# Reordered first-iteration setup work on the vector and tensor engines: weight sums, degrees, low-word flag, first relation tiles and gate-weight waits

A Trainium2 kernel in raw Bass, reviewed for correctness before it was run.

## The reference

~~~python
import numpy as np
import jax
import jax.numpy as jnp
def _softmax(x, axis=-1):
    return jax.nn.softmax(x, axis=axis)
def _gelu(x):
    return jax.nn.gelu(x, approximate=True)
def _silu(x):
    return jax.nn.silu(x)
def _sigmoid(x):
    return jax.nn.sigmoid(x)
def _layernorm(x, axis=-1, eps=1e-05):
    m = jnp.mean(x, axis=axis, keepdims=True)
    v = jnp.var(x, axis=axis, keepdims=True)
    return (x - m) / jnp.sqrt(v + eps)
def _scatter_add(tgt, idx, src, axis=0):
    return tgt.at[idx].add(src)
def _segment_sum(src, seg, n):
    return jax.ops.segment_sum(src, seg, n)
kernel_name = 'mk_adj_resnorm_d4_adj_r2_f75899'
def setup_inputs(seed: int=0):
    np.random.seed(seed)
    _w = jnp.asarray
    def _rec_inputs():
        import jax
        import jax.numpy as jnp
        _gk = jax.random.key(seed)
        x = 7.22e-05 + 1 * jax.random.normal(jax.random.fold_in(_gk, 1), (16, 512, 256), jnp.float32)
        _a = jax.random.bernoulli(jax.random.fold_in(_gk, 2), 0.03125, (512, 512))
        _af = _a.astype(jnp.float32)
        adj = _af
        return (x, adj)
    x, adj = _rec_inputs()
    def _L0_gnn_setup():
        import jax, jax.numpy as jnp
        import numpy as np
        B, N, D = (8, 1024, 256)
        key = jax.random.key(seed)
        k1, k2, k3, k4, k5 = jax.random.split(key, 5)
        neuron_states = jax.random.normal(k1, (B, N, D), dtype=jnp.float32)
        adjacency = jax.random.randint(k2, (N, N), 0, 2).astype(jnp.float32)
        scale = 1.0 / np.sqrt(D)
        Wq = jax.random.normal(k3, (D, D), dtype=jnp.float32) * scale
        Wk = jax.random.normal(k4, (D, D), dtype=jnp.float32) * scale
        Wv = jax.random.normal(k5, (D, D), dtype=jnp.float32) * scale
        return {'neuron_states': neuron_states, 'adjacency': adjacency, 'Wq': Wq, 'Wk': Wk, 'Wv': Wv}
    _L0_gnn_all = _L0_gnn_setup()
    _L0_gnn_in = {k: v for k, v in _L0_gnn_all.items() if k in ('Wq', 'Wk', 'Wv')}
    del _L0_gnn_all
    def _L1_gnn_setup():
        import jax, jax.numpy as jnp
        import numpy as np
        B, N, F_IN, F_OUT = (16, 1024, 256, 256)
        key = jax.random.key(seed)
        k1, k2, k3 = jax.random.split(key, 3)
        x = jax.random.normal(k1, (B, N, F_IN), dtype=jnp.float32)
        adj = jax.random.uniform(k2, (N, N), dtype=jnp.float32)
        bound = np.sqrt(6.0 / F_OUT)
        weight = jax.random.uniform(k3, (F_IN, F_OUT), dtype=jnp.float32, minval=-bound, maxval=bound)
        bias = jnp.zeros((F_OUT,), dtype=jnp.float32)
        return {'x': x, 'adj': adj, 'weight': weight, 'bias': bias}
    _L1_gnn_all = _L1_gnn_setup()
    _L1_gnn_in = {k: v for k, v in _L1_gnn_all.items() if k in ('weight', 'bias')}
    del _L1_gnn_all
    def _L2_gnn_setup():
        import jax, jax.numpy as jnp
        import numpy as np
        B, N, D, T = (64, 128, 256, 3)
        def _lin(v, W, b):
            return jnp.einsum('...i,oi->...o', v, W) + b
        key = jax.random.key(seed)
        ks = jax.random.split(key, 12)
        s2 = 1.0 / np.sqrt(2 * D)
        s1 = 1.0 / np.sqrt(D)
        return {'x': jax.random.normal(ks[0], (B, N, D), jnp.float32), 'in_mat': jax.random.uniform(ks[1], (N, N), jnp.float32) / N, 'out_mat': jax.random.uniform(ks[2], (N, N), jnp.float32) / N, 'w3_w': jax.random.normal(ks[3], (D, 2 * D), jnp.float32) * s2, 'w3_b': jnp.zeros((D,), jnp.float32), 'u3_w': jax.random.normal(ks[4], (D, D), jnp.float32) * s1, 'u3_b': jnp.zeros((D,), jnp.float32), 'w4_w': jax.random.normal(ks[5], (D, 2 * D), jnp.float32) * s2, 'w4_b': jnp.zeros((D,), jnp.float32), 'w5_w': jax.random.normal(ks[6], (D, 2 * D), jnp.float32) * s2, 'w5_b': jnp.zeros((D,), jnp.float32), 'u5_w': jax.random.normal(ks[7], (D, D), jnp.float32) * s1, 'u5_b': jnp.zeros((D,), jnp.float32)}
    _L2_gnn_all = _L2_gnn_setup()
    _L2_gnn_in = {k: v for k, v in _L2_gnn_all.items() if k in ('w3_w', 'w3_b', 'u3_w', 'u3_b', 'w4_w', 'w4_b', 'w5_w', 'w5_b', 'u5_w', 'u5_b')}
    del _L2_gnn_all
    def _L3_gnn_setup():
        import jax, jax.numpy as jnp
        import numpy as np
        B, N, D, H = (4, 1024, 256, 8)
        HD = D // H
        key = jax.random.key(seed)
        ks = jax.random.split(key, 10)
        x = jax.random.normal(ks[0], (B, N, D), dtype=jnp.float32)
        adj = (jax.random.uniform(ks[1], (N, N)) < 0.1).astype(jnp.float32)
        s = 1.0 / np.sqrt(D)
        Wq = jax.random.normal(ks[2], (D, D), dtype=jnp.float32) * s
        Wk = jax.random.normal(ks[3], (D, D), dtype=jnp.float32) * s
        Wv = jax.random.normal(ks[4], (D, D), dtype=jnp.float32) * s
        Wo = jax.random.normal(ks[5], (D, D), dtype=jnp.float32) * s
        bq = jnp.zeros((D,), jnp.float32)
        bk = jnp.zeros((D,), jnp.float32)
        bv = jnp.zeros((D,), jnp.float32)
        bo = jnp.zeros((D,), jnp.float32)
        return {'x': x, 'adj': adj, 'Wq': Wq, 'bq': bq, 'Wk': Wk, 'bk': bk, 'Wv': Wv, 'bv': bv, 'Wo': Wo, 'bo': bo}
    _L3_gnn_all = _L3_gnn_setup()
    _L3_gnn_in = {k: v for k, v in _L3_gnn_all.items() if k in ('Wq', 'bq', 'Wk', 'bk', 'Wv', 'bv', 'Wo', 'bo')}
    del _L3_gnn_all
    return {'x': x, 'adj': adj, 'L0_gnn_Wq': _L0_gnn_in['Wq'], 'L0_gnn_Wk': _L0_gnn_in['Wk'], 'L0_gnn_Wv': _L0_gnn_in['Wv'], 'L1_gnn_weight': _L1_gnn_in['weight'], 'L1_gnn_bias': _L1_gnn_in['bias'], 'L2_gnn_w3_w': _L2_gnn_in['w3_w'], 'L2_gnn_w3_b': _L2_gnn_in['w3_b'], 'L2_gnn_u3_w': _L2_gnn_in['u3_w'], 'L2_gnn_u3_b': _L2_gnn_in['u3_b'], 'L2_gnn_w4_w': _L2_gnn_in['w4_w'], 'L2_gnn_w4_b': _L2_gnn_in['w4_b'], 'L2_gnn_w5_w': _L2_gnn_in['w5_w'], 'L2_gnn_w5_b': _L2_gnn_in['w5_b'], 'L2_gnn_u5_w': _L2_gnn_in['u5_w'], 'L2_gnn_u5_b': _L2_gnn_in['u5_b'], 'L3_gnn_Wq': _L3_gnn_in['Wq'], 'L3_gnn_bq': _L3_gnn_in['bq'], 'L3_gnn_Wk': _L3_gnn_in['Wk'], 'L3_gnn_bk': _L3_gnn_in['bk'], 'L3_gnn_Wv': _L3_gnn_in['Wv'], 'L3_gnn_bv': _L3_gnn_in['bv'], 'L3_gnn_Wo': _L3_gnn_in['Wo'], 'L3_gnn_bo': _L3_gnn_in['bo']}
def reference(x, adj, L0_gnn_Wq, L0_gnn_Wk, L0_gnn_Wv, L1_gnn_weight, L1_gnn_bias, L2_gnn_w3_w, L2_gnn_w3_b, L2_gnn_u3_w, L2_gnn_u3_b, L2_gnn_w4_w, L2_gnn_w4_b, L2_gnn_w5_w, L2_gnn_w5_b, L2_gnn_u5_w, L2_gnn_u5_b, L3_gnn_Wq, L3_gnn_bq, L3_gnn_Wk, L3_gnn_bk, L3_gnn_Wv, L3_gnn_bv, L3_gnn_Wo, L3_gnn_bo):
    import jax
    import jax.numpy as jnp
    def _L0_gnn_ref(neuron_states, adjacency, Wq, Wk, Wv):
        import jax, jax.numpy as jnp
        import numpy as np
        B, N, D = (8, 1024, 256)
        q = jnp.einsum('bnd,ed->bne', neuron_states, Wq)
        k = jnp.einsum('bnd,ed->bne', neuron_states, Wk)
        v = jnp.einsum('bnd,ed->bne', neuron_states, Wv)
        rel = jnp.einsum('bnd,bmd->bnm', q, k)
        rel = adjacency.T[None, :, :] * rel
        rel = rel / jnp.linalg.norm(rel, axis=2, keepdims=True)
        return jnp.einsum('bnm,bmd->bnd', rel, v)
    def _L1_gnn_ref(x, adj, weight, bias):
        import jax, jax.numpy as jnp
        import numpy as np
        B, N, F_IN, F_OUT = (16, 1024, 256, 256)
        deg = adj.sum(axis=1)
        deg_inv_sqrt = jnp.where(deg > 0, jax.lax.rsqrt(deg), 0.0)
        norm_adj = adj * deg_inv_sqrt[:, None] * deg_inv_sqrt[None, :]
        support = jnp.einsum('bni,io->bno', x, weight)
        output = jnp.einsum('nm,bmo->bno', norm_adj, support)
        return output + bias
    def _L2_gnn_ref(x, in_mat, out_mat, w3_w, w3_b, u3_w, u3_b, w4_w, w4_b, w5_w, w5_b, u5_w, u5_b):
        import jax, jax.numpy as jnp
        import numpy as np
        B, N, D, T = (64, 128, 256, 3)
        def _lin(v, W, b):
            return jnp.einsum('...i,oi->...o', v, W) + b
        h = x
        for _ in range(T):
            a_in = jnp.einsum('nm,bmd->bnd', in_mat, h)
            a_out = jnp.einsum('nm,bmd->bnd', out_mat, h)
            av = jnp.concatenate([a_in, a_out], axis=-1)
            z = jax.nn.sigmoid(_lin(av, w3_w, w3_b) + _lin(h, u3_w, u3_b))
            r = jax.nn.sigmoid(_lin(av, w4_w, w4_b) + _lin(h, u3_w, u3_b))
            hv = jnp.tanh(_lin(av, w5_w, w5_b) + _lin(r * h, u5_w, u5_b))
            h = (1.0 - z) * h + z * hv
        return h
    def _L3_gnn_ref(x, adj, Wq, bq, Wk, bk, Wv, bv, Wo, bo):
        import jax, jax.numpy as jnp
        import numpy as np
        B, N, D, H = (4, 1024, 256, 8)
        HD = D // H
        b, n, d = x.shape
        q = (x @ Wq + bq).reshape(b, n, H, HD)
        k = (x @ Wk + bk).reshape(b, n, H, HD)
        v = (x @ Wv + bv).reshape(b, n, H, HD)
        scores = jnp.einsum('bqhd,bkhd->bhqk', q, k) / jnp.sqrt(jnp.float32(HD))
        scores = scores + (1.0 - adj)[None, None, :, :] * -1000000000.0
        attn = jax.nn.softmax(scores, axis=-1)
        out = jnp.einsum('bhqk,bkhd->bqhd', attn, v).reshape(b, n, d)
        return out @ Wo + bo
    x = _layernorm(x + _L0_gnn_ref(x, adj, L0_gnn_Wq, L0_gnn_Wk, L0_gnn_Wv), axis=-1)
    x = _layernorm(x + _L1_gnn_ref(x, adj, L1_gnn_weight, L1_gnn_bias), axis=-1)
    x = _layernorm(x + _L2_gnn_ref(x, adj, adj, L2_gnn_w3_w, L2_gnn_w3_b, L2_gnn_u3_w, L2_gnn_u3_b, L2_gnn_w4_w, L2_gnn_w4_b, L2_gnn_w5_w, L2_gnn_w5_b, L2_gnn_u5_w, L2_gnn_u5_b), axis=-1)
    x = _layernorm(x + _L3_gnn_ref(x, adj, L3_gnn_Wq, L3_gnn_bq, L3_gnn_Wk, L3_gnn_bk, L3_gnn_Wv, L3_gnn_bv, L3_gnn_Wo, L3_gnn_bo), axis=-1)
    return x
_drawn_inputs = setup_inputs
def setup_inputs(seed=0):
    import zlib
    import numpy as np
    out = dict(_drawn_inputs(seed))
    spreads = {'L1_gnn_bias': (0.0, 0.1),
     'L2_gnn_w3_b': (0.0, 0.1),
     'L2_gnn_u3_b': (0.0, 0.267),
     'L2_gnn_w4_b': (0.0, 2.0),
     'L2_gnn_w5_b': (0.0, 0.1),
     'L2_gnn_u5_b': (0.0, 0.1),
     'L3_gnn_bq': (0.0, 0.279),
     'L3_gnn_bk': (0.0, 2.0),
     'L3_gnn_bv': (0.0, 0.1),
     'L3_gnn_bo': (0.0, 0.1)}
    factors = {}
    for name, (base, spread) in spreads.items():
        noise = np.random.default_rng([zlib.crc32(name.encode()), seed]).standard_normal(out[name].shape)
        drawn = base * np.exp(spread * noise) if base else spread * noise
        out[name] = jnp.asarray(drawn.astype(out[name].dtype))
    for name, factor in factors.items():
        out[name] = (out[name] * factor).astype(out[name].dtype)
    return out
~~~

## The kernel before

This version passed the check below.

Parts that the change does not touch are left out, as marked.

~~~python
import numpy as np
from contextlib import ExitStack
import concourse.bass as bass
from concourse import mybir
F32 = mybir.dt.float32
F32R = mybir.dt.float32r
ALU = mybir.AluOpType
ACT = mybir.ActivationFunctionType
AX = mybir.AxisListType
P = 128
STEPS = 3
HEADS = 8
EPS = 1e-5
NEG = 1.0e9
def gnn_stack(nc, x, x_t, adj, wq0, wk0, wv0, w1, b1, w3, bw3, u3, bu3, w4, bw4, w5, bw5, u5, bu5,
              wq, bq, wk, bk, wv, bv, wo, bo, out):
    B, N, D = x.shape
    NT = N // P
    DT = D // P
    HD = D // HEADS
    UNIT = 2 * DT * N
    CHUNKS = 16
    TILES = 2 * CHUNKS
    RING = 8
    SLOTS = 6
# ... lines 26 to 29 left out
    with ExitStack() as ctx:
        def sb(name, shape, dt=F32):
            return ctx.enter_context(nc.sbuf_tensor(name, shape, dt))
        def sem(name):
            return ctx.enter_context(nc.semaphore(name))
# ... lines 35 to 38 left out
        W = {n: sb(f"W_{n}", [P, 2, DT, D], F32R) for n in wnames}
# ... lines 40 to 76 left out
        H, L = 0, 1
        XNS = rview(0, NT, D)
        HTS = rview(1, DT, N)
        AB0 = rview(2, DT, N)
        AB1 = rview(3, DT, N)
        UB, RELH, RELL = HTS, whole(3), whole(5)
        SRC = rview(4, 4, N, units=2)
        OT = rview(4, DT, N)
        STK = rview(6, 2, N, units=2)
        X3T = rview(7, DT, N)
        LONE = rview(0, 2, N)
        SC = fview(0, RING, N)
        X4 = fview(RING * N, NT, D)
        LATER = (RING + 2) * N
        REL = fview(LATER, NT, N)
        hT = fview(LATER, DT, N)
        tr = thv = fview(LATER + DT * N, DT, N)
        XS = fview(LATER + DT * N, NT, D)
        tz = fview(LATER + 2 * DT * N, DT, N)
        XIN = fview(LATER + 2 * DT * N, NT, D)
        XT = fview(LATER + 3 * DT * N, DT, N)
        xg, x3 = xn[:, 0], xn[:, 1]
        ps = ctx.enter_context(nc.psum_tensor("ps", [P, 8, N], F32))
        PT_BANK, O_BANK = 6, 7
        QK_BANK = (6, 7, 1, 7)
        ROOT = (1.0 / 16, 1.0 / 32)
        CHAIN_G, CHAIN_T, CHAIN_O = 4 + 4 + 2 + 8 * STEPS, 4, 4
# ... lines 104 to 110 left out
            return 4 + c if k in (5, 9, 13) else PT_BANK
        adj_in = sem("adj_loaded"); w0_in = sem("layer_0_weights_loaded"); w2_in = sem("layer_2_weights_loaded")
        w3_in = sem("other_weights_loaded"); wv0_in = sem("layer_0_values_loaded"); c_set = sem("setup_dve_chain")
        VIA_PSUM = ["w4", "wd", "w5", "u3", "u5"]
        WT_BANK = [6, 7, 4, 5, 6]
        HALVED = ("w4", "wd", "w5", "u3", "u5")
        G0_BANK, WV0_BANK, ADJ_BANK = 4, 5, (6, 7, 4, 5)
        DIRECT = ["w1", "wk", "wv", "wo", "wq"]
        s_act = sem("setup_act"); s_dve = sem("setup_dve"); s_pe = sem("setup_pe"); s_pool = sem("setup_pool")
        NW, ND = len(VIA_PSUM), len(DIRECT)
        g0_ps, wv0_ps, adjT_ps, flag_ps, wt_ps, crow_ps = 0, 1, 2, 2 + NT, 3 + NT, 3 + NT + NW
        g0_h, wv0_h, adjT_h, lo_sum, w1_h, wt_h, wd_h = 0, 1, 2, 2 + NT, 3 + NT, 4 + NT, 4 + NT + NW
        g0_l, wv0_l, adjT_l, deg, w2_sum, lo_flag, flag = 0, 1, 2, 2 + NT, 3 + NT, 7 + NT, 8 + NT
        wt_l, bv_r, biases = 9 + NT, 9 + NT + NW, 10 + NT + NW
        consts, w1_l, deg_r, wq_s, wd_l, mask_r = 0, 5, 6, 7, 8, 7 + ND
        SSQ_BANK = 7
        W3_LOADS = 4 + 1 + 8 + 2
        x_in = sem("x_loaded"); xt_in = sem("xT_loaded"); out_done = sem("out_stored")
        xT_h = sem("xT_h"); xT_l = sem("xT_l"); xs_h = sem("x_split_h"); xs_l = sem("x_split")
        y_ps = sem("y_ps"); y_h = sem("y_h"); y_l = sem("y_l")
        s_ps = sem("gram_ps"); rel_f = sem("rel_masked"); rel_h = sem("rel_h"); rel_l = sem("rel_l")
        sq_f = sem("rel_squared"); ssq_ps = sem("ssq_ps"); ssq_c = sem("ssq_copied"); rn_r = sem("rnorm_ready")
        sq_s = sem("squares_summed")
        u_ps = sem("u_ps"); u_h = sem("u_h"); u_l = sem("u_l"); o_ps = sem("o_ps")
        ln_m = [sem(f"means_of_norm_{k}") for k in range(2)]
        ln_q = [sem(f"squares_of_norm_{k}") for k in range(2)]
        ln_v = [sem(f"var_of_norm_{k}") for k in range(4)]
        ln_r = [sem(f"rstd_of_norm_{k}") for k in range(4)]
        x1s_f = sem("x1_scaled"); x1s_h = sem("x1s_h"); x1s_l = sem("x1s_l")
        x1_r = sem("x1_ready"); xb_r = sem("x1_plus_bias")
        t_ps = sem("t_ps"); t_h = sem("t_h"); t_l = sem("t_l"); o1_ps = sem("o1_ps")
        x2_r = sem("x2_ready"); hT_ps = sem("hT_ps"); h_c = sem("h_copied")
        hT_h = sem("hT_h"); hT_l = sem("hT_l"); xn_h = sem("hn_h"); xn_l = sem("hn_l")
        a_ps = sem("a_ps"); a_h = sem("a_h"); a_l = sem("a_l")
# ... lines 145 to 240 left out
        def _(gp):
# ... lines 242 to 248 left out
            def xT_lo(b):
                gp.wait_ge(xT_h, b + 1)
                nc.gpsimd.tensor_tensor(HTS[:, L], XT, f32(HTS[:, H]), ALU.subtract).then_inc(xT_l, 1)
            def other_weights():
                nc.gpsimd.tensor_scalar(stq, stq, float(HD) ** -0.5, 1.0, ALU.mult, ALU.mult).then_inc(s_pool, 1)
                for k, name in enumerate(DIRECT[1:]):
                    gp.wait_ge(s_act, wd_h + k + 1)
                    nc.gpsimd.tensor_tensor(W[name][:, L], direct[name], f32(W[name][:, H]),
                                            ALU.subtract).then_inc(s_pool, 1)
                gp.wait_ge(s_pool, wd_l + ND - 1)
                gp.wait_ge(s_pe, crow_ps + 1)
                nc.gpsimd.tensor_scalar(mask[:, :, :], adj_n[:, :, :], -1.0, NEG, ALU.add, ALU.mult).then_inc(s_pool, 1)
            def split_x(i):
# ... lines 262 to 266 left out
                gp.wait_ge(xs_h, i + 1)
                nc.gpsimd.tensor_tensor(XNS[:, L], XIN, f32(XNS[:, H]), ALU.subtract).then_inc(xs_l, 1)
            def rstd_of(k, b):
                for c in range(2):
# ... lines 271 to 283 left out
            def squares(i):
                for c in range(2):
                    gp.wait_ge(sq_f, i * 2 + (c + 1))
                    nc.gpsimd.tensor_tensor(REL[:, 2 * c], REL[:, 2 * c], REL[:, 2 * c + 1], ALU.add).then_inc(sq_s, 1)
                gp.wait_ge(sq_s, i * 3 + 2)
                nc.gpsimd.tensor_tensor(REL[:, 0], REL[:, 0], REL[:, 2], ALU.add).then_inc(sq_s, 1)
            def add_row(x, row, signal):
                for s in range(NT):
                    ins = nc.gpsimd.tensor_tensor(x[:, s], x[:, s], row[:, :], ALU.add)
                ins.then_inc(signal, 1)
            def body(i, t, o):
# ... lines 295 to 308 left out
                if i is not None:
                    split_x(i)
                    squares(i)
                    if i == 0:
                        gp.wait_ge(s_act, w1_h + 1)
                        nc.gpsimd.tensor_tensor(W["w1"][:, L], st1, f32(W["w1"][:, H]), ALU.subtract).then_inc(s_pool, 1)
                    gp.wait_ge(ssq_c, i + 1)
                    nc.gpsimd.tensor_tensor(rnorm[:, :], ssq[:, :], mhalf[:, 0:NT], ALU.pow).then_inc(rn_r, 1)
                    if i == 0:
                        gp.wait_ge(s_dve, deg + 1)
                        nc.gpsimd.tensor_tensor(dtmp[:, 2, :], dtmp[:, 1, :], mhalf[:, 0:NT],
                                                ALU.pow).then_inc(s_pool, 1)
# ... lines 321 to 332 left out
                if t is not None:
                    for k in range(6, 15):
                        if k >= 10 and k < 10 + NT:
                            if k == 10:
# ... lines 337 to 339 left out
                                if isinstance(t, int) and t == 0:
                                    gp.wait_ge(s_dve, biases + 1)
                            ins = nc.gpsimd.tensor_tensor(X4[:, k - 10], x3[:, k - 10], crow[:, :], ALU.add)
                            if k == 9 + NT:
# ... lines 344 to 352 left out
        def _(act):
# ... lines 354 to 375 left out
            def body(i, t, o):
# ... lines 377 to 398 left out
                def rel_hi(c):
                    act.wait_ge(rel_f, i * 2 + (c + 1))
                    copy(RELH[:, half(c)], REL[:, half(c)]).then_inc(rel_h, 1)
                def qk_hi(k):
                    act.wait_ge(qk_ps, t * 4 + (k + 1))
                    if isinstance(t, int) and t == 0:
                        act.wait_ge(s_dve, biases + 1)
                    nc.scalar.activation(SRC[:, 1 - k // 2, 2 * (k % 2)], ps[:, qk_bank(k, i is None)], ACT.Identity,
                                         bias=cols[:, (BQ, BK)[k % 2], k // 2:k // 2 + 1]).then_inc(qk_h, 1)
# ... lines 408 to 442 left out
                if i is not None:
                    for c in range(2):
                        act.wait_ge(rel_l, i * 2 + (c + 1))
                        nc.scalar.activation(REL[:, half(c)], REL[:, half(c)], ACT.Square).then_inc(sq_f, 1)
                    if i == 0:
                        act.wait_ge(s_dve, adjT_l + NT)
                        nc.scalar.activation(pT[:, 0:2], f32(adjT[:, L]), ACT.Abs, accum_out=inexact[:, 0:1]).then_inc(s_act, 1)
                        act.wait_ge(w3_in, 16 * W3_LOADS)
# ... lines 451 to 519 left out
                for j in range(STEPS):
                    Z, D_, A, B_, C, E = [4 * j + k for k in range(2, 8)]
# ... lines 522 to 589 left out
        def _(dve):
            TT, STT, TS = nc.vector.tensor_tensor, nc.vector.scalar_tensor_tensor, nc.vector.tensor_scalar
# ... lines 592 to 597 left out
            dve.wait_ge(xT_h, 1)
            TT(HTS[:, L], XT, f32(HTS[:, H]), ALU.subtract).then_inc(xT_l, 1)
            for name, bank, at in (("g0", G0_BANK, g0_h), ("wv0", WV0_BANK, wv0_h)):
                dve.wait_ge(s_act, at + 1)
                TT(W[name][:, L], ps[:, bank, :].rearrange("p (a b) -> p a b", a=DT), f32(W[name][:, H]),
                   ALU.subtract).then_inc(s_dve, 1)
            def adjacency(s):
                dve.wait_ge(s_act, adjT_h + s + 1)
                TT(adjT[:, L, s], ps[:, ADJ_BANK[s], :], f32(adjT[:, H, s]), ALU.subtract).then_inc(s_dve, 1)
            def degrees():
                prep(nc.vector.reduce_sum(dtmp[:, 0, :], adj_n[:, :, :], AX.X))
                settled()
                TS(dtmp[:, 1, :], dtmp[:, 0, :], 1.2e-38, None, ALU.max).then_inc(s_dve, 1)
            def first_sums():
                dve.wait_ge(w2_in, 16 * 5)
                prep(TT(st4[:, :, 0:D], st4[:, :, 0:D], st4[:, :, D:2 * D], ALU.add))
                prep(TT(st3[:, :, 0:D], st3[:, :, 0:D], st3[:, :, D:2 * D], ALU.add))
            def other_sums():
                settled()
                dve.sem_inc(s_dve, 1)
                TT(st3[:, :, 0:D], st3[:, :, 0:D], st4[:, :, 0:D], ALU.subtract).then_inc(s_dve, 1)
                TT(st5[:, :, 0:D], st5[:, :, 0:D], st5[:, :, D:2 * D], ALU.add).then_inc(s_dve, 1)
                TS(stu5, stu5, 0.5, None, ALU.mult).then_inc(s_dve, 1)
            def flag_and_degrees():
                dve.wait_ge(s_act, lo_sum + 1)
                TS(inexact[:, 1:2], inexact[:, 0:1], 0.0, None, ALU.not_equal).then_inc(s_dve, 1)
                dve.wait_ge(s_pool, deg_r + 1)
                prep(TS(dtmp[:, 0, :], dtmp[:, 0, :], 0.0, None, ALU.is_gt))
                settled()
                prep(TT(dinv[:, :], dtmp[:, 0, :], dtmp[:, 2, :], ALU.mult))
                settled()
            def gate_weights(ks):
                for k in ks:
                    name = VIA_PSUM[k]
                    dve.wait_ge(s_act, wt_h + k + 1)
                    STT(W[name][:, L], ps[:, WT_BANK[k], :].rearrange("p (a b) -> p a b", a=DT),
                        0.5 if name in HALVED else 1.0, f32(W[name][:, H]), ALU.mult, ALU.subtract).then_inc(s_dve, 1)
            def bias_rows():
                for d in range(DT):
                    ins = TS(bvb[:, d, :], ident[:, :], 0.0, cols[:, BV, d:d + 1], ALU.mult, ALU.add)
                ins.then_inc(s_dve, 1)
                prep(TS(cols[:, BQ, :], cols[:, BQ, :], float(HD) ** -0.5, None, ALU.mult))
                prep(TT(cols[:, BZ, :], cols[:, BW3, :], cols[:, BU3, :], ALU.add))
                prep(TT(cols[:, BR, :], cols[:, BW4, :], cols[:, BU3, :], ALU.add))
                prep(TT(cols[:, BH, :], cols[:, BW5, :], cols[:, BU5, :], ALU.add))
                settled()
                prep(TS(cols[:, BZ, :], cols[:, BZ, :], 0.5, None, ALU.mult))
                prep(TS(cols[:, BR, :], cols[:, BR, :], 0.5, None, ALU.mult))
                settled()
            def last_row():
                dve.wait_ge(s_pe, crow_ps + 1)
                TT(crow[:, :], crow[:, :], ps[:, 5, 0:D], ALU.add).then_inc(s_dve, 1)
            def body(i, t, o):
                first = isinstance(i, int) and i == 0
                count = {"g": 0, "t": 0, "o": 0}
                chains = {"g": (c_g, i, CHAIN_G), "t": (c_t, t, CHAIN_T), "o": (c_o, o, CHAIN_O)}
# ... lines 654 to 670 left out
                def variance(which, k, c, n):
                    after(which, n)
                    shift, scale = ((EPS, 1.0), (EPS, 0.25), (4 * EPS, 1.0), (EPS, 1.0))[k]
                    TS(veps[:, k, half(c)], mv[:, k, half(c), 1], shift, scale, ALU.add, ALU.mult).then_inc(ln_v[k], 1)
                def normalize(dst, x, k, c, b, signal=None):
                    dve.wait_ge(ln_r[k], b * 2 + (c + 1))
                    for s in (2 * c, 2 * c + 1):
                        ins = TS(dst[:, s], x[:, s], mv[:, k, s, 0:1], rstd[:, k, s:s + 1], ALU.subtract, ALU.mult)
                    if signal is not None:
                        ins.then_inc(signal, 1)
                def sums_and_means(k, ready, scale, x):
                    for c in range(2):
                        dve.wait_ge(ready, i * 2 + (c + 1))
                        for s in (2 * c, 2 * c + 1):
                            ins = STT(xg[:, s], natural(2)[:, s], scale[:, s:s + 1], x[:, s], ALU.mult, ALU.add,
                                      accum_out=xsum[:, k, s:s + 1])
                        after("g", mark("g", ins))
                        TS(nmean[:, k, half(c)], xsum[:, k, half(c)], -ROOT[k] / D, None, ALU.mult).then_inc(ln_m[k], 1)
                    for c in range(2):
                        n = mark("g", TS(mv[:, k, half(c), 0], xsum[:, k, half(c)], 1.0 / D, None, ALU.mult))
                    after("g", n)
                    for c in range(2):
                        dve.wait_ge(ln_q[k], i * 2 + (c + 1))
                        TS(veps[:, k, half(c)], vsum[:, k, half(c)], (EPS, 0.25 * EPS)[k], None, ALU.add).then_inc(ln_v[k], 1)
                def tile_lo(dst, b, d, ready, value, signal):
                    dve.wait_ge(ready, value)
                    TT(dst[:, L, d], ps[:, b + d], f32(dst[:, H, d]), ALU.subtract).then_inc(signal, 1)
                def out_lo(b, gr):
                    dve.wait_ge(ot_h, b * 2 + (gr + 1))
                    TT(OT[:, L, gr], ps[:, O_BANK, :], f32(OT[:, H, gr]), ALU.subtract).then_inc(ot_l, 1)
                def masked(k):
                    if k == 0 and isinstance(t, int) and t == 0:
                        dve.wait_ge(s_pool, mask_r + 1)
                    for u in range(2):
                        s = 2 * k + u
                        dve.wait_ge(sc_ps, t * TILES + (s + 1))
                        settle(dve, "dve")
                        nc.vector.tensor_tensor_reduce(
                            out=SC[:, s % RING], in0=ps[:, (4 if i is not None else lone_bank(k)) + u], in1=mask[:, 2 * (k % 8 // 4) + u], scale=-1.0,
                            scalar=3.0e38, op0=ALU.add, op1=ALU.min, accum_out=nmax[:, s:s + 1]).then_inc(ttr, 1)
                def rel_of(c):
                    if first:
                        dve.wait_ge(adj_in, 16)
                    dve.wait_ge(s_ps, i * 2 + (c + 1))
                    TT(REL[:, half(c)], pair(2 * c), adj_n[:, half(c)], ALU.mult).then_inc(rel_f, 1)
                def rel_lo(c):
                    dve.wait_ge(rel_h, i * 2 + (c + 1))
                    TT(RELL[:, half(c)], REL[:, half(c)], f32(RELH[:, half(c)]), ALU.subtract).then_inc(rel_l, 1)
                def qk_lo(k):
                    dve.wait_ge(qk_h, t * 4 + (k + 1))
                    STT(SRC[:, 1 - k // 2, 2 * (k % 2) + L], ps[:, qk_bank(k, i is None)],
                        cols[:, (BQ, BK)[k % 2], k // 2:k // 2 + 1], f32(SRC[:, 1 - k // 2, 2 * (k % 2)]),
                        ALU.add, ALU.subtract).then_inc(qk_l, 1)
                if t is not None:
                    for c in range(2):
                        dve.wait_ge(tp_ps, t * 6 + (4 + c + 1))
                        TT(xg[:, half(c)], natural(0)[:, half(c)], xg[:, half(c)], ALU.add).then_inc(x3a, 1)
                if i is not None:
                    tile_lo(AB0, 2, 0, y_h, i * 2 + 1, y_l)
                if t is not None:
                    dve.wait_ge(x3a, t * 2 + 2)
# ... lines 732 to 738 left out
                if t is not None:
                    if o is not None:
                        dve.wait_ge(xc_r, o + 1)
                    if t == 0:
                        dve.wait_ge(s_pool, wd_l + ND - 1)
                        dve.wait_ge(s_pe, crow_ps + 1)
                    normalize(x3, xg, 2, 0, t)
                if i is not None:
                    rel_of(0)
                if t is not None:
                    normalize(x3, xg, 2, 1, t, x3_r)
                if first:
                    first_sums()
                if i is not None:
                    rel_of(1)
                    rel_lo(0)
                    rel_lo(1)
                if first:
                    for s in range(NT):
                        adjacency(s)
                    degrees()
                if t is not None:
                    for d in range(DT):
                        tile_lo(X3T, 4, d, x3_h, t * 2 + (d + 1), x3_l)
                if o is not None:
                    out_lo(o, 1)
                if i is not None:
                    tile_lo(UB, 0, 0, u_h, i * 2 + 1, u_l)
                    tile_lo(UB, 0, 1, u_h, i * 2 + 2, u_l)
                if t is not None:
                    qk_lo(0)
                if i is not None:
                    dve.wait_ge(ssq_ps, i + 1)
                    nc.vector.tensor_copy(ssq[:, :], ps[:, SSQ_BANK if first else 0, 0:NT]).then_inc(ssq_c, 1)
                if first:
                    other_sums()
                if t is not None:
                    qk_lo(1)
                def out_half_lo(hf):
                    cq = slice(hf * 2 * P, (hf + 1) * 2 * P)
                    dve.wait_ge(ot_h, t * 2 + (2 + hf))
                    TT(OT[:, L, 1, cq], ps[:, O_BANK, cq], f32(OT[:, H, 1, cq]), ALU.subtract).then_inc(ot_l, 1)
                def end_half(c):
                    dve.wait_ge(yo_ps, t * 2 + (c + 1))
                    dve.wait_ge(xc_r, t + 1)
                    dve.wait_ge(x3_r, t + 1)
                    after("t", mark("t", TT(xg[:, half(c)], natural(4)[:, half(c)], x3[:, half(c)], ALU.add)))
                    variance("t", 3, c, aggregate("t", 3, c, stats_of("t", xg, 3, c)))
                if i is None:
                    masked(0)
                    dve.wait_ge(yo_ps, o * 2 + 2)
                    dve.wait_ge(xc_r, o + 1)
                    TT(X4, natural(4), X4, ALU.add).then_inc(x4a, 1)
                    masked(1)
                    qk_lo(2)
# ... lines 794 to 797 left out
                    for k in range(CHUNKS):
                        if k >= SLOTS:
                            dve.wait_ge(pv, t * 4 + ((k - SLOTS) // 4 + 1))
                        elif k < 4:
                            dve.wait_ge(pv, o * 4 + 4)
                        dve.wait_ge(pt_ps, t * TILES + (2 * k + 2))
# ... lines 804 to 817 left out
                            out_lo(t, 0)
                        if k == 12:
                            out_half_lo(0)
                    end_half(0)
                    out_half_lo(1)
                    end_half(1)
                    for c in range(2):
                        normalize(xg, xg, 3, c, t, x4_r)
                    return
                if i is not None:
                    dve.wait_ge(rn_r, i + 1)
                    if first:
                        flag_and_degrees()
                        dve.wait_ge(s_pool, w1_l + 1)
                    sums_and_means(0, o_ps, rnorm, XIN)
                if first:
                    dve.wait_ge(s_pe, flag_ps + 1)
                    nc.vector.tensor_copy(any_lo[:, :], ps[0:1, 4, 0:1]).then_inc(s_dve, 1)
                if i is not None:
                    for c in range(2):
                        dve.wait_ge(ln_r[0], i * 2 + (c + 1))
                        n = mark("g", TT(rsd[:, half(c)], rstd[:, 0, half(c)], dinv[:, half(c)], ALU.mult))
                        after("g", n)
                        for s in (2 * c, 2 * c + 1):
                            ins = TS(XS[:, s], xg[:, s], mv[:, 0, s, 0:1], rsd[:, s:s + 1], ALU.subtract, ALU.mult)
                        ins.then_inc(x1s_f, 1)
                    for c in range(2):
                        dve.wait_ge(x1s_h, i * 2 + (c + 1))
                        TT(XNS[:, L, half(c)], XS[:, half(c)], f32(XNS[:, H, half(c)]), ALU.subtract).then_inc(x1s_l, 1)
                if o is not None:
                    dve.wait_ge(yo_ps, o * 2 + 2)
                    dve.wait_ge(xc_r, o + 1)
                    TT(X4, natural(4), X4, ALU.add).then_inc(x4a, 1)
                if i is not None:
                    normalize(xg, xg, 0, 0, i)
                    normalize(xg, xg, 0, 1, i, x1_r)
                if first:
                    gate_weights(range(4))
                if i is not None:
# ... lines 857 to 867 left out
                if i is not None:
                    for c in range(2):
                        dve.wait_ge(xn_h, i * 6 + (c + 1))
                        TT(XNS[:, L, half(c)], xg[:, half(c)], f32(XNS[:, H, half(c)]), ALU.subtract).then_inc(xn_l, 1)
                if t is not None:
                    qk_lo(2)
                    masked(1)
                if i is not None:
                    for d in range(DT):
                        dve.wait_ge(hT_h, i * 6 + (d + 1))
                        TT(HTS[:, L, d], hT[:, d], f32(HTS[:, H, d]), ALU.subtract).then_inc(hT_l, 1)
                if first:
                    gate_weights([4])
# ... lines 881 to 883 left out
                for j in range(STEPS):
                    A, B_, C, E = [4 * (j + 1) + k for k in range(4)]
# ... lines 886 to 908 left out
                    if i is not None:
                        for d in range(DT):
                            dve.wait_ge(r_t, m + (d + 1))
                            after("g", mark("g", STT(tr[:, d], tr[:, d], 1.0, hT[:, d], ALU.add, ALU.mult)))
                            after("g", mark("g", nc.vector.tensor_copy(AB1[:, H, d], tr[:, d])))
                            TT(AB1[:, L, d], tr[:, d], f32(AB1[:, H, d]), ALU.subtract).then_inc(rh_l, 1)
                    if t is not None and j == 0:
                        masked(A)
# ... lines 917 to 928 left out
                    if i is not None:
# ... lines 930 to 933 left out
                        if j < STEPS - 1:
                            for d in range(DT):
                                dve.wait_ge(hT_h, m + (2 + d + 1))
                                TT(HTS[:, L, d], hT[:, d], f32(HTS[:, H, d]), ALU.subtract).then_inc(hT_l, 1)
                            for c in range(2):
                                dve.wait_ge(xn_h, m + (2 + c + 1))
                                TT(XNS[:, L, half(c)], natural(0)[:, half(c)], f32(XNS[:, H, half(c)]),
                                   ALU.subtract).then_inc(xn_l, 1)
                    if t is not None and j == 0:
                        masked(E)
# ... lines 944 to 947 left out
        def _(pe):
            mm = nc.tensor.matmul
            def mm3(dst, w_h, w_l, m_h, m_l, first, last, again=False):
                mm(dst, w_h, m_h, start=first, stop=False, skip_group_check=again)
                mm(dst, w_l, m_h, start=False, stop=False, skip_group_check=again)
                return mm(dst, w_h, m_l, start=False, stop=last, skip_group_check=again)
            def block_of(b, w, src, q, d, first, last, again=False):
                c = slice(q * P, (q + 1) * P)
                return mm3(ps[:, b + q, :], w[:, H, d, c], w[:, L, d, c], src[:, H, d], src[:, L, d],
# ... lines 957 to 1007 left out
            pe.wait_ge(wv0_in, 16)
            transposed(WV0_BANK, stv0)
            def adjacency(s):
                if s >= 2:
                    pe.wait_ge(s_dve, (g0_l, wv0_l)[s - 2] + 1)
                for r in range(NT):
                    ins = nc.tensor.transpose(ps[:, ADJ_BANK[s], r * P:(r + 1) * P], adj_n[:, r, s * P:(s + 1) * P],
                                              ident[:, :])
                ins.then_inc(s_pe, 1)
            def gate_weights(ks):
                for k in ks:
                    src = (st4, st3, st5, stu3, stu5)[k]
                    pe.wait_ge(s_dve, w2_sum + min(k + 1, 4))
                    if k == 2:
                        pe.wait_ge(s_dve, flag + 1)
                    if k == 4:
                        pe.wait_ge(s_act, wt_h + 1)
                        pe.wait_ge(s_dve, wt_l + 1)
                    transposed(WT_BANK[k], src)
            lo_words = None
            def body(i, t, o):
                nonlocal lo_words
                first = i == 0
                def score(k):
                    slot = k % 4
# ... lines 1033 to 1092 left out
                if i is not None:
                    pe.wait_ge(xT_l, i + 1)
                    if first:
                        pe.wait_ge(s_dve, g0_l + 1)
                    else:
                        pe.wait_ge(z_t, i * 6)
# ... lines 1099 to 1124 left out
                if o is not None and i is not None:
                    values(o, 3)
                if first:
                    adjacency(2)
                    adjacency(3)
                if t is not None:
                    if i is None:
                        pe.wait_ge(pt_c, o * TILES + TILES - 2)
                    pe.wait_ge(x3_r, t + 1)
                    for d in range(DT):
                        for s in range(NT):
                            ins = nc.tensor.transpose(ps[:, 4 + d, s * P:(s + 1) * P], x3[:, s, d * P:(d + 1) * P],
                                                      ident[:, :])
                        ins.then_inc(x3_ps, 1)
                if i is None:
                    values(o, 3)
                if i is not None:
                    pe.wait_ge(xs_l, i + 1)
                    for s in range(NT):
                        if s % 2 == 0:
                            pe.wait_ge(rel_l, i * 2 + (s // 2 + 1))
                        for q in range(DT):
                            c = slice(q * P, (q + 1) * P)
                            ins = mm3(ps[:, q, :], XNS[:, H, s, c], XNS[:, L, s, c], RELH[:, s], RELL[:, s],
                                      s == 0, s == NT - 1)
                            if s == NT - 1:
                                ins.then_inc(u_ps, 1)
                def qk_of(k):
                    w, c = W[("wq", "wk")[k % 2]], slice(k // 2 * P, (k // 2 + 1) * P)
                    for d in range(DT):
                        ins = mm3(ps[:, qk_bank(k, i is None), :], w[:, H, d, c], w[:, L, d, c], X3T[:, H, d], X3T[:, L, d],
                                  d == 0, d == DT - 1)
# ... lines 1157 to 1164 left out
                if i is not None:
                    if first:
                        pe.wait_ge(s_dve, adjT_l + NT)
                    else:
                        pe.wait_ge(u_l, i * 2 + 1)
# ... lines 1170 to 1241 left out
                if first:
                    pe.wait_ge(s_dve, lo_flag + 1)
                    mm(ps[0:1, 4, 0:1], inexact[:, 1:2], ones1[:, :], start=True, stop=True).then_inc(s_pe, 1)
                    gate_weights(range(4))
                    pe.wait_ge(s_dve, flag + 1)
                    lo_words = pe.value_load(any_lo[0:1, 0:1])
                if o is not None:
# ... lines 1249 to 1260 left out
                if i is not None:
                    if first:
                        pe.wait_ge(s_pool, w1_l + 1)
                    for d in range(DT):
                        pe.wait_ge(t_l, i * 2 + (d + 1))
                        for s in range(NT):
# ... lines 1267 to 1269 left out
                            if d == DT - 1 and s % 2 == 1:
                                ins.then_inc(o1_ps, 1)
                if first:
                    gate_weights([4])
                if t is not None:
# ... lines 1275 to 1277 left out
                    qk_of(3)
                    back(t, 0, 1)
                for c in range(2):
                    if i is not None:
                        pe.wait_ge(x2_r, i * 2 + (c + 1))
                        for s in (2 * c, 2 * c + 1):
                            for d in range(DT):
                                ins = nc.tensor.transpose(ps[:, 2 + d, s * P:(s + 1) * P], xg[:, s, d * P:(d + 1) * P],
                                                          ident[:, :])
                                if s == NT - 1:
                                    ins.then_inc(hT_ps, 1)
                def u3_of(j):
                    if j > 0:
                        pe.wait_ge(z_t, i * 6 + 2 * j)
                    for d in range(DT):
                        pe.wait_ge(hT_l, i * 6 + (2 * j + d + 1))
                        for q in range(DT):
                            ins = block_of(2, W["u3"], HTS, q, d, d == 0, False)
                    if j == STEPS - 1:
                        ins.then_inc(u3_ps, 1)
                for j in range(STEPS):
                    Z, D_, A, B_, C, E = [4 * j + k for k in range(2, 8)]
                    if first and j == 0:
                        pe.wait_ge(s_dve, wt_l + NW)
                    if first and j == 1:
                        pe.wait_ge(s_dve, bv_r + 1)
                        for d in range(DT):
                            ins = mm(ps[:, 5, 0:D], bvb[:, d, :], sto[:, d, :], start=d == 0, stop=d == DT - 1)
                        ins.then_inc(s_pe, 1)
                    if i is not None:
                        m = i * 6 + 2 * j
                        if j > 0:
                            u3_of(j)
                    if t is not None and j == 1:
                        score(7)
                    if i is not None:
# ... lines 1314 to 1342 left out
                    for q in range(DT):
                        if i is not None:
                            pe.wait_ge(r_t, m + (q + 1))
                            for d in range(DT):
                                ins = block_of(2, W["wd"], AB0, q, d, False, d == DT - 1, True)
                            ins.then_inc(z_ps, 1)
                        if t is not None and j == 0 and q == 0:
                            back(t, D_, 0)
                            score(B_)
                    if t is not None and j > 0:
                        back(t, D_, 0)
                    if t is None:
                        pe.wait_ge(rh_l, m + 2)
                        for q in range(DT):
                            for d in range(DT):
                                ins = block_of(0, W["u5"], AB1, q, d, False, d == DT - 1)
                            ins.then_inc(v_ps, 1)
                    for d in range(DT):
                        if i is not None and t is not None:
                            pe.wait_ge(rh_l, m + (d + 1))
                            for q in range(DT):
                                ins = block_of(0, W["u5"], AB1, q, d, False, d == DT - 1)
                                if d == DT - 1:
                                    ins.then_inc(v_ps, 1)
                        if t is not None and d == 0:
# ... lines 1368 to 1386 left out
_INS = ["x", "x_T", "adj", "L0_gnn_Wq", "L0_gnn_Wk", "L0_gnn_Wv", "L1_gnn_weight", "L1_gnn_bias",
# ... lines 1388 to 1390 left out
def kernel(**inputs):
# ... lines 1392 to 1396 left out
    for name in _INS:
        a = np.ascontiguousarray(laid.get(name, inputs.get(name)))
        arrays[f"in_{name}"] = a
        args.append(nc.dram_tensor(f"in_{name}", a.shape, mybir.dt.from_np(a.dtype), kind="ExternalInput").ap())
    shape = tuple(inputs["x"].shape)
    args.append(nc.dram_tensor("out_0", shape, F32, kind="ExternalOutput").ap())
# ... lines 1403 to 1406 left out
~~~

## The change

The first trip has no earlier batch to overlap with, so setup work on the vector engine delays the matmuls. The change moves the weight sums, degree sum and low-word flag to points where that engine would otherwise idle. It releases the first row tile of the relation's low half through its own semaphore, so the next matmuls start sooner. The `s_dve` numbering follows the new order, and the tensor engine waits for four gate weights before the first `u3` product and for `u5` only at its own first use.

~~~diff
--- before.py
+++ after.py
@@ -119,17 +119,19 @@
         s_act = sem("setup_act"); s_dve = sem("setup_dve"); s_pe = sem("setup_pe"); s_pool = sem("setup_pool")
         NW, ND = len(VIA_PSUM), len(DIRECT)
         g0_ps, wv0_ps, adjT_ps, flag_ps, wt_ps, crow_ps = 0, 1, 2, 2 + NT, 3 + NT, 3 + NT + NW
         g0_h, wv0_h, adjT_h, lo_sum, w1_h, wt_h, wd_h = 0, 1, 2, 2 + NT, 3 + NT, 4 + NT, 4 + NT + NW
-        g0_l, wv0_l, adjT_l, deg, w2_sum, lo_flag, flag = 0, 1, 2, 2 + NT, 3 + NT, 7 + NT, 8 + NT
+        g0_l, wv0_l, adjT_l, deg, lo_flag, flag = 0, 1, 2, 2 + NT, 4 + NT, 8 + NT
+        w2_sum = (3 + NT, 5 + NT, 6 + NT, 7 + NT, 7 + NT)
         wt_l, bv_r, biases = 9 + NT, 9 + NT + NW, 10 + NT + NW
         consts, w1_l, deg_r, wq_s, wd_l, mask_r = 0, 5, 6, 7, 8, 7 + ND
         SSQ_BANK = 7
         W3_LOADS = 4 + 1 + 8 + 2
         x_in = sem("x_loaded"); xt_in = sem("xT_loaded"); out_done = sem("out_stored")
         xT_h = sem("xT_h"); xT_l = sem("xT_l"); xs_h = sem("x_split_h"); xs_l = sem("x_split")
         y_ps = sem("y_ps"); y_h = sem("y_h"); y_l = sem("y_l")
         s_ps = sem("gram_ps"); rel_f = sem("rel_masked"); rel_h = sem("rel_h"); rel_l = sem("rel_l")
+        rel_s = sem("first_row_tile_of_the_first_rel_l")
         sq_f = sem("rel_squared"); ssq_ps = sem("ssq_ps"); ssq_c = sem("ssq_copied"); rn_r = sem("rnorm_ready")
         sq_s = sem("squares_summed")
         u_ps = sem("u_ps"); u_h = sem("u_h"); u_l = sem("u_l"); o_ps = sem("o_ps")
         ln_m = [sem(f"means_of_norm_{k}") for k in range(2)]
@@ -611,17 +613,19 @@
             def first_sums():
                 dve.wait_ge(w2_in, 16 * 5)
                 prep(TT(st4[:, :, 0:D], st4[:, :, 0:D], st4[:, :, D:2 * D], ALU.add))
                 prep(TT(st3[:, :, 0:D], st3[:, :, 0:D], st3[:, :, D:2 * D], ALU.add))
-            def other_sums():
+            def sums_settled():
                 settled()
                 dve.sem_inc(s_dve, 1)
+            def other_sums():
                 TT(st3[:, :, 0:D], st3[:, :, 0:D], st4[:, :, 0:D], ALU.subtract).then_inc(s_dve, 1)
                 TT(st5[:, :, 0:D], st5[:, :, 0:D], st5[:, :, D:2 * D], ALU.add).then_inc(s_dve, 1)
                 TS(stu5, stu5, 0.5, None, ALU.mult).then_inc(s_dve, 1)
-            def flag_and_degrees():
+            def low_flag():
                 dve.wait_ge(s_act, lo_sum + 1)
                 TS(inexact[:, 1:2], inexact[:, 0:1], 0.0, None, ALU.not_equal).then_inc(s_dve, 1)
+            def degree_roots():
                 dve.wait_ge(s_pool, deg_r + 1)
                 prep(TS(dtmp[:, 0, :], dtmp[:, 0, :], 0.0, None, ALU.is_gt))
                 settled()
                 prep(TT(dinv[:, :], dtmp[:, 0, :], dtmp[:, 2, :], ALU.mult))
@@ -679,8 +683,11 @@
                     if signal is not None:
                         ins.then_inc(signal, 1)
                 def sums_and_means(k, ready, scale, x):
                     for c in range(2):
+                        if first and k == 0 and c == 1:
+                            other_sums()
+                            degree_roots()
                         dve.wait_ge(ready, i * 2 + (c + 1))
                         for s in (2 * c, 2 * c + 1):
                             ins = STT(xg[:, s], natural(2)[:, s], scale[:, s:s + 1], x[:, s], ALU.mult, ALU.add,
                                       accum_out=xsum[:, k, s:s + 1])
@@ -715,8 +722,12 @@
                     TT(REL[:, half(c)], pair(2 * c), adj_n[:, half(c)], ALU.mult).then_inc(rel_f, 1)
                 def rel_lo(c):
                     dve.wait_ge(rel_h, i * 2 + (c + 1))
                     TT(RELL[:, half(c)], REL[:, half(c)], f32(RELH[:, half(c)]), ALU.subtract).then_inc(rel_l, 1)
+                def rel_lo_tile(c, s):
+                    dve.wait_ge(rel_h, i * 2 + (c + 1))
+                    TT(RELL[:, 2 * c + s], REL[:, 2 * c + s], f32(RELH[:, 2 * c + s]),
+                       ALU.subtract).then_inc((rel_s, rel_l)[s], 1)
                 def qk_lo(k):
                     dve.wait_ge(qk_h, t * 4 + (k + 1))
                     STT(SRC[:, 1 - k // 2, 2 * (k % 2) + L], ps[:, qk_bank(k, i is None)],
                         cols[:, (BQ, BK)[k % 2], k // 2:k // 2 + 1], f32(SRC[:, 1 - k // 2, 2 * (k % 2)]),
@@ -747,17 +758,20 @@
                     rel_of(0)
                 if t is not None:
                     normalize(x3, xg, 2, 1, t, x3_r)
                 if first:
-                    first_sums()
-                if i is not None:
+                    rel_lo_tile(0, 0)
+                    rel_of(1)
+                    rel_lo_tile(0, 1)
+                    rel_lo(1)
+                elif i is not None:
                     rel_of(1)
                     rel_lo(0)
                     rel_lo(1)
                 if first:
                     for s in range(NT):
                         adjacency(s)
-                    degrees()
+                    first_sums()
                 if t is not None:
                     for d in range(DT):
                         tile_lo(X3T, 4, d, x3_h, t * 2 + (d + 1), x3_l)
                 if o is not None:
@@ -770,9 +784,11 @@
                 if i is not None:
                     dve.wait_ge(ssq_ps, i + 1)
                     nc.vector.tensor_copy(ssq[:, :], ps[:, SSQ_BANK if first else 0, 0:NT]).then_inc(ssq_c, 1)
                 if first:
-                    other_sums()
+                    degrees()
+                    sums_settled()
+                    low_flag()
                 if t is not None:
                     qk_lo(1)
                 def out_half_lo(hf):
                     cq = slice(hf * 2 * P, (hf + 1) * 2 * P)
@@ -826,9 +842,8 @@
                     return
                 if i is not None:
                     dve.wait_ge(rn_r, i + 1)
                     if first:
-                        flag_and_degrees()
                         dve.wait_ge(s_pool, w1_l + 1)
                     sums_and_means(0, o_ps, rnorm, XIN)
                 if first:
                     dve.wait_ge(s_pe, flag_ps + 1)
@@ -1016,9 +1031,9 @@
                 ins.then_inc(s_pe, 1)
             def gate_weights(ks):
                 for k in ks:
                     src = (st4, st3, st5, stu3, stu5)[k]
-                    pe.wait_ge(s_dve, w2_sum + min(k + 1, 4))
+                    pe.wait_ge(s_dve, w2_sum[k] + 1)
                     if k == 2:
                         pe.wait_ge(s_dve, flag + 1)
                     if k == 4:
                         pe.wait_ge(s_act, wt_h + 1)
@@ -1140,9 +1155,13 @@
                     values(o, 3)
                 if i is not None:
                     pe.wait_ge(xs_l, i + 1)
                     for s in range(NT):
-                        if s % 2 == 0:
+                        if first and s == 0:
+                            pe.wait_ge(rel_s, 1)
+                        elif first and s == 1:
+                            pe.wait_ge(rel_l, 1)
+                        elif s % 2 == 0:
                             pe.wait_ge(rel_l, i * 2 + (s // 2 + 1))
                         for q in range(DT):
                             c = slice(q * P, (q + 1) * P)
                             ins = mm3(ps[:, q, :], XNS[:, H, s, c], XNS[:, L, s, c], RELH[:, s], RELL[:, s],
@@ -1286,8 +1305,10 @@
                                                           ident[:, :])
                                 if s == NT - 1:
                                     ins.then_inc(hT_ps, 1)
                 def u3_of(j):
+                    if first and j == 0:
+                        pe.wait_ge(s_dve, wt_l + NW - 1)
                     if j > 0:
                         pe.wait_ge(z_t, i * 6 + 2 * j)
                     for d in range(DT):
                         pe.wait_ge(hT_l, i * 6 + (2 * j + d + 1))
@@ -1296,10 +1317,8 @@
                     if j == STEPS - 1:
                         ins.then_inc(u3_ps, 1)
                 for j in range(STEPS):
                     Z, D_, A, B_, C, E = [4 * j + k for k in range(2, 8)]
-                    if first and j == 0:
-                        pe.wait_ge(s_dve, wt_l + NW)
                     if first and j == 1:
                         pe.wait_ge(s_dve, bv_r + 1)
                         for d in range(DT):
                             ins = mm(ps[:, 5, 0:D], bvb[:, d, :], sto[:, d, :], start=d == 0, stop=d == DT - 1)
@@ -1351,8 +1370,10 @@
                             score(B_)
                     if t is not None and j > 0:
                         back(t, D_, 0)
                     if t is None:
+                        if j == 0:
+                            pe.wait_ge(s_dve, wt_l + NW)
                         pe.wait_ge(rh_l, m + 2)
                         for q in range(DT):
                             for d in range(DT):
                                 ins = block_of(0, W["u5"], AB1, q, d, False, d == DT - 1)
~~~

## The check

The check is the build for the chip, then a run in the instruction-level simulator with its race detector on. The run must end, and the outputs must be finite and agree with the reference within bounds. The ways it can end:

A. it passes
B. a data race: two accesses to the same memory (SBUF, PSUM or DRAM) that nothing orders, a PSUM bank conflict among them
C. a semaphore race: a wait that different increments can meet, or an increment or clear that is not ordered with a wait and can change what the wait sees
D. deadlock or hang: instructions wait on each other for ever, whether the build finds the cycle, the simulator stops, or the run times out
E. NaN or inf turns up in an output or on the way
F. wrong values: finite, but they differ from the reference by more than the check allows
G. a read of memory that was never written or still holds another tile's data, or an access out of bounds
H. the build refuses the kernel: no space, an operand or instruction that the hardware rules do not allow, or a check of the builder such as low-precision accumulation
I. the chip stops the program with an error

## The review, before the run

`s_dve` was recounted with NT=4 and NW=5, since every setup wait on `s_dve` depends on it.
- g0 and wv0 give 1 and 2, and the four `adjacency` tiles give 3 to 6.
- `degrees` gives 7 (`deg`+1), the `sem_inc` gives 8 (`w2_sum[0]`+1), and `low_flag` gives 9 (`lo_flag`+1).
- `other_sums` gives 10, 11 and 12, matching `w2_sum[1..3]`+1; `w2_sum[4]` also waits for 12, the `stu5` scaling.
- The `any_lo` copy gives 13 (`flag`+1). Gate weights give 14 to 18, so `wt_l + NW - 1` = 17 covers w4, wd, w5 and u3, and 18 adds u5.

All of these agree.

**`rel_l` and `rel_s`.** Trip 0 gives `rel_s` one increment and `rel_l` two: tile (0,1), then `rel_lo(1)`. Later trips still count from `i * 2`. PE waits for `rel_s` at s=0, `rel_l`≥1 at s=1 and `rel_l`≥2 at s=2. ACT squares half 0 in place after `rel_l`≥1, behind both DVE reads of that half. PE may now write banks 0 and 1 while `rel_of(1)` reads `pair(2)`, taken as banks 2 and 3. `rel_of(0)`, which read banks 0 and 1, precedes the `rel_s` instruction in DVE order.

**Deadlock.**
- `low_flag` waits for ACT's Abs, which follows the squares. DVE has already waited for `ssq_ps`, so those are done, and Abs needs only `s_dve`≥6.
- `other_sums` now sits behind `o_ps`≥1, while PE's second gate transpose needs 10. The old code already required both `o_ps` increments before PE could pass `flag + 1`, so the o matmuls precede the gate transposes.
- `degree_roots` needs Pool's seventh increment, which needs `deg`+1, and DVE has issued that already.

**PSUM reuse.** Bank 7 held ssq and then takes wd; value 10 comes after the ssq copy. Bank 4 holds the flag and then w5, guarded by `flag + 1`. Bank 6 goes from w4 to u5 behind `wt_l + 1`. Bank 5 takes crow behind `bv_r + 1` = 19.

**Same-engine hazards.** `sums_settled` waits for the st3/st4 sums before the later subtraction. `degree_roots` settles `dinv` before `rsd` uses it. The chain counters marked "g" are untouched.

**Gate-weight wait.** The call to `u3_of(0)` is not shown. `u3` opens the bank-2 group with start=True, and w4 and wd accumulate onto it, so neither can precede it. w5 ahead of it is conceivable but unlikely. u5 in the `t is None` branch waits for 18.

**Least trusted place.** `degrees()` ends with `TS(dtmp[:, 1, :], ...).then_inc(s_dve, 1)`. Directly after it, `sums_settled()` runs `settled()`, then `dve.sem_inc(s_dve, 1)`. The `c_set` count covers the reduce and the weight sums but not that `TS`.

The Trainium skill's PSUM page warns that a sequencer-only increment does not show that earlier engine work has completed. On that reading `sem_inc` could take `s_dve` from 6 to 7 first. Pool's `gp.wait_ge(s_dve, deg + 1)` would then pass before `dtmp[:, 1, :]` is written.

Before the change, the ssq copy that signals `ssq_c` came after this `TS`, and Pool waits for `ssq_c` first, so the wait was safe. Now the copy precedes `degrees()` and that cover is gone. If the simulator retires `sem_inc` in order behind the `TS`, nothing goes wrong. If it models the sequencer separately, the outcome is a semaphore race or a race on `dtmp`. The visible code does not settle which.

Every other wait is for 8 or more, which needs both increments, or for 6 or less, which `settled()` protects.

**Numerics.** Operations and operands are the same, except that the first trip's `rel_lo(0)` is split into two row tiles; otherwise only their order changed.

Chances: A 0.60, B 0.11, C 0.18, D 0.04, E 0.01, F 0.02, G 0.02, H 0.02, I 0.00.

Forecast: A

## The result

The version failed with a semaphore race.

~~~text
SemaphoreRace: Pool (I-1006) waits for semaphore $107 setup_dve >= 7, which can be met by DVE (I-7882) (incremented it to 7) and also by DVE (I-7882) (incremented it to 7), DVE (I-7884) (incremented it to 8), DVE (I-7886) (incremented it to 9): on hardware the wait may pass after either.
~~~

## The repair

A later version passed the same check. Against the failing version:

~~~diff
--- before.py
+++ after.py
@@ -114,20 +114,20 @@
         VIA_PSUM = ["w4", "wd", "w5", "u3", "u5"]
         WT_BANK = [6, 7, 4, 5, 6]
         HALVED = ("w4", "wd", "w5", "u3", "u5")
         G0_BANK, WV0_BANK, ADJ_BANK = 4, 5, (6, 7, 4, 5)
         DIRECT = ["w1", "wk", "wv", "wo", "wq"]
         s_act = sem("setup_act"); s_dve = sem("setup_dve"); s_pe = sem("setup_pe"); s_pool = sem("setup_pool")
         NW, ND = len(VIA_PSUM), len(DIRECT)
         g0_ps, wv0_ps, adjT_ps, flag_ps, wt_ps, crow_ps = 0, 1, 2, 2 + NT, 3 + NT, 3 + NT + NW
         g0_h, wv0_h, adjT_h, lo_sum, w1_h, wt_h, wd_h = 0, 1, 2, 2 + NT, 3 + NT, 4 + NT, 4 + NT + NW
-        g0_l, wv0_l, adjT_l, deg, lo_flag, flag = 0, 1, 2, 2 + NT, 4 + NT, 8 + NT
-        w2_sum = (3 + NT, 5 + NT, 6 + NT, 7 + NT, 7 + NT)
+        g0_l, wv0_l, adjT_l, deg, lo_flag, flag = 0, 1, 2, 3 + NT, 4 + NT, 8 + NT
+        w2_sum = (2 + NT, 5 + NT, 6 + NT, 7 + NT, 7 + NT)
         wt_l, bv_r, biases = 9 + NT, 9 + NT + NW, 10 + NT + NW
         consts, w1_l, deg_r, wq_s, wd_l, mask_r = 0, 5, 6, 7, 8, 7 + ND
         SSQ_BANK = 7
         W3_LOADS = 4 + 1 + 8 + 2
         x_in = sem("x_loaded"); xt_in = sem("xT_loaded"); out_done = sem("out_stored")
         xT_h = sem("xT_h"); xT_l = sem("xT_l"); xs_h = sem("x_split_h"); xs_l = sem("x_split")
         y_ps = sem("y_ps"); y_h = sem("y_h"); y_l = sem("y_l")
         s_ps = sem("gram_ps"); rel_f = sem("rel_masked"); rel_h = sem("rel_h"); rel_l = sem("rel_l")
         rel_s = sem("first_row_tile_of_the_first_rel_l")
@@ -779,20 +779,20 @@
                 if i is not None:
                     tile_lo(UB, 0, 0, u_h, i * 2 + 1, u_l)
                     tile_lo(UB, 0, 1, u_h, i * 2 + 2, u_l)
                 if t is not None:
                     qk_lo(0)
                 if i is not None:
                     dve.wait_ge(ssq_ps, i + 1)
                     nc.vector.tensor_copy(ssq[:, :], ps[:, SSQ_BANK if first else 0, 0:NT]).then_inc(ssq_c, 1)
                 if first:
+                    sums_settled()
                     degrees()
-                    sums_settled()
                     low_flag()
                 if t is not None:
                     qk_lo(1)
                 def out_half_lo(hf):
                     cq = slice(hf * 2 * P, (hf + 1) * 2 * P)
                     dve.wait_ge(ot_h, t * 2 + (2 + hf))
                     TT(OT[:, L, 1, cq], ps[:, O_BANK, cq], f32(OT[:, H, 1, cq]), ALU.subtract).then_inc(ot_l, 1)
                 def end_half(c):
                     dve.wait_ge(yo_ps, t * 2 + (c + 1))
~~~

## Which parts matter

Each of these was run through the same check:

- only the part of the repair at lines 123 to 124 (from `g0_l, wv0_l, adjT_l, deg, lo_flag, flag = 0, 1, 2, 2 + NT, 4 + NT, 8 +`) of the failing version: passed the check
- only the part of the repair at lines 788 to 789 (from `degrees()`) of the failing version: read memory that it had not written, or went out of bounds ("RuntimeError: Attempt to read data for sbuf tensor dtmp (id: 27) accessed memory that's uninitialized")

## Why

The fault is one semaphore, `s_dve`, being raised in two different ways back to back. In the first trip the failing version runs `degrees()`, `sums_settled()`, `low_flag()`. `degrees()` ends with the instruction that writes the clamped degrees, `TS(dtmp[:, 1, :], dtmp[:, 0, :], 1.2e-38, None, ALU.max).then_inc(s_dve, 1)`. That increment fires when the instruction completes. `sums_settled()` then runs `settled()` and `dve.sem_inc(s_dve, 1)`, an increment that belongs to no compute instruction.

With NT=4, `s_dve` stands at 6 after the four `adjacency` tiles. In program order the `TS` makes it 7, the `sem_inc` 8 and `low_flag` 9. Pool waits for `deg + 1` = 2 + 4 + 1 = 7 and then raises `dtmp[:, 1, :]` to a power. The tool names that value, and its three increments to 7, 8 and 9 fit these three lines. The even spacing of 7882, 7884 and 7886 also fits if one wait stands between each pair; the body of `settled()` is left out, so that is an inference.

Nothing visible holds the `sem_inc` behind the `TS`. `settled()` apparently counts the `prep` instructions through `c_set`, and the `TS` is not one of them. `degrees()` has already called `settled()` after its reduce, so the second call has nothing new to wait for. The `sem_inc` may therefore be the increment that takes the count from 6 to 7, and Pool would pass before the clamped degrees exist. The Trainium skill's page "PSUM — Partial Sum Buffer" says a sequencer instruction's increment can fire while earlier engine work is still in flight.

Before the change the same two increments existed, but `degrees()` came before the ssq copy. Pool waits for `ssq_c` before `deg + 1`, and that copy follows the `TS` on the vector engine. The copy ordered Pool behind the `TS` whatever value `s_dve` showed. Moving `degrees()` below the copy removed that cover.

The repair has two parts. The renumbering sets `deg` to 3 + NT and `w2_sum[0]` to 2 + NT, so Pool now waits for 8. That part alone passed the check. With the failing order kept, 8 needs two increments, and `low_flag` comes behind the other two in the engine's order. So 8 means that both the `TS` and the `sem_inc` have happened, in whichever order. This cures the race and does not merely silence the report. The lower PE wait of 7 is harmless, because PE has already waited for `lo_flag + 1` = 9 before `gate_weights(range(4))`.

The swap of `sums_settled()` and `degrees()` cures nothing alone. With `deg` still 2 + NT, the `sem_inc` becomes the seventh increment, and Pool reads `dtmp` before the `TS` writes it. The run of that part stopped with "Attempt to read data for sbuf tensor dtmp (id: 27) accessed memory that's uninitialized". Together with the renumbering, the swap makes the numbers follow program order again; it is not needed to pass.

The evidence does not settle how the checker builds its second set, in particular why it lists the increment to 9 as well.

## On a chip

It could do harm on a chip: the skill's PSUM page says a sequencer-only increment is no completion signal, so Pool could read `dtmp[:, 1, :]` early and corrupt `dinv` and layer 1. How often the `TS` would lose that race is shown by nothing here.

## The review in hindsight

The review found the fault and then bet against it. Its "Least trusted place" names the `TS`, the `sem_inc`, the Pool wait for `deg + 1`, the step from 6 to 7 and the lost `ssq_c` cover. The semaphore, the Pool wait for 7 and the vector engine's increments match the tool's message, which says nothing of `ssq_c`. It still gave A 0.60 and C 0.18.

The step that went wrong is "The visible code does not settle which." It treated the outcome as hanging on whether the simulator retires `sem_inc` in order. The check runs a race detector, so what counts is whether Pool's wait for 7 can be met without the `TS`, and the code shows no wait on the `TS` before `dve.sem_inc(s_dve, 1)`.

The earlier sentence "All of these agree" was right for the count in program order, but agreement of numbers does not prove that the seventh increment is the one the waiter needs.

The remark "Every other wait is for 8 or more, which needs both increments" was sound. It already contained the cure: moving Pool's wait to 8 belongs to the part of the repair that passed alone.

## What to carry to other kernels

When one semaphore is raised both by compute instructions and by bare increments such as `sem_inc`, do not trust program order to hold a bare increment behind an earlier compute instruction that nothing has waited for; check that a wait's value needs every increment it stands for. When work is moved across an instruction, check which waiters were ordered by that instruction through another semaphore, as Pool was here through `ssq_c`. Where two increments cannot be ordered, check whether the awaited count can be reached without one of them, later increments on the same semaphore included; here the renumbering alone, which made Pool wait for 8, passed the check.
